# A change to a kernel

A Trainium2 kernel in Tile for eight cores. Each change is traced through the code before it is run; then its result is given, and at the end why.

## The inputs

From the reference program:

~~~python
kernel_name = 'mk_seq_postln_d1_jaxref_r4_942cfd'
~~~

The reference program's inputs, by name, type and shape, before any split over the cores:

~~~text
L0_attn_x: bfloat16 [4, 2048, 256]
L0_attn_sin: bfloat16 [1369, 16]
L0_attn_cos: bfloat16 [1369, 16]
L0_attn_w_qkv: bfloat16 [256, 768]
L0_attn_b_qkv: bfloat16 [768]
L0_attn_w_proj: bfloat16 [256, 256]
L0_attn_b_proj: bfloat16 [256]
L0_ffn_w_gate: bfloat16 [704, 256]
L0_ffn_w_up: bfloat16 [704, 256]
L0_ffn_w_down: bfloat16 [256, 704]
~~~

## The kernel

This version passes the check below.

~~~python
import concourse.bass as bass
import concourse.tile as tile
from concourse import mybir
from concourse.masks import make_identity
F32 = mybir.dt.float32
BF16 = mybir.dt.bfloat16
I32 = mybir.dt.int32
ALU = mybir.AluOpType
ACTF = mybir.ActivationFunctionType
AX = mybir.AxisListType
N_TOK, C, H, DH = 2048, 256, 16, 16
N_ROPE = 1369
PREFIX = N_TOK - N_ROPE
OWN = N_TOK // 2
INTER = 704
GROUP = [list(range(8))]
ALL = ("core_a", "core_b", "hbm")
def input_shard_spec():
    return {
        "L0_attn_x": (("core_a", "core_b"), None, None),
        "L0_ffn_w_gate": (ALL, None),
        "L0_ffn_w_up": (ALL, None),
        "L0_ffn_w_down": (ALL, None),
    }
def kernel(tc, ins, outs):
    nc = tc.nc
    x = ins["L0_attn_x"]
    cos, sin = ins["L0_attn_cos"], ins["L0_attn_sin"]
    w_qkv, b_qkv = ins["L0_attn_w_qkv"], ins["L0_attn_b_qkv"]
    w_proj, b_proj = ins["L0_attn_w_proj"], ins["L0_attn_b_proj"]
    w_gate, w_up, w_down = ins["L0_ffn_w_gate"], ins["L0_ffn_w_up"], ins["L0_ffn_w_down"]
    out = outs[0]
    V, S, G, T, SY = nc.vector, nc.scalar, nc.gpsimd, nc.tensor, nc.sync
    from contextlib import ExitStack
    with ExitStack() as es:
        pool = lambda **k: es.enter_context(tc.tile_pool(**k))
        cst = pool(name="cst", bufs=1)
        dram = pool(name="dram", bufs=1, space=bass.MemoryType.DRAM)
        wk = pool(name="wk", bufs=2)
        pP = pool(name="pP", bufs=12)
        psS = es.enter_context(tc.psum_pool(name="psS", bufs=3))
        psO = es.enter_context(tc.psum_pool(name="psO", bufs=1))
        psM = es.enter_context(tc.psum_pool(name="psM", bufs=1))
        pid = SY.partition_id()
        half = pid % 2
        vpid = V.partition_id()
        vhalf = vpid % 2
        csn = cst.tile([128, 2, 16, DH], BF16, name="csn")
        V.memset(csn[:, 0], 1.0)
        V.memset(csn[:, 1], 0.0)
        p0, j0 = PREFIX // 16, PREFIX % 16
        for i, src in ((0, cos), (1, sin)):
            S.dma_start(
                out=csn[p0 + 1 : 128, i],
                in_=src[16 - j0 : N_ROPE, :].rearrange("(p j) d -> p j d", j=16),
            )
            S.dma_start(out=csn[p0 : p0 + 1, i, j0:16, :], in_=src[0 : 16 - j0, :].unsqueeze(0))
        xn = cst.tile([128, 16, C], BF16, name="xn")
        xv = x[0, :, :].rearrange("(p j) c -> p j c", j=16)
        wqkv = cst.tile([128, 2, 3 * C], BF16, name="wqkv")
        wv_ = w_qkv[:, :].rearrange("(c p) n -> p c n", p=128)
        for q in range(4):
            hf = half if q < 2 else (1 - half)
            SY.dma_start(
                out=xn[:, q * 4 : q * 4 + 4, :],
                in_=xv[:, bass.ds(hf * 8 + (q % 2) * 4, 4), :],
            )
            if q == 0:
                S.dma_start(out=wqkv[:, :, 0 : 2 * C], in_=wv_[:, :, 0 : 2 * C])
        bqkv = cst.tile([1, 3 * C], BF16, name="bqkv")
        S.dma_start(out=bqkv[:], in_=b_qkv[:].unsqueeze(0))
        S.dma_start(out=wqkv[:, :, 2 * C : 3 * C], in_=wv_[:, :, 2 * C : 3 * C])
        bv_bc = cst.tile([128, C], BF16, name="bv_bc")
        SY.dma_start(out=bv_bc[:], in_=b_qkv[2 * C : 3 * C].partition_broadcast(128))
        bp_bc = cst.tile([128, C], BF16, name="bp_bc")
        SY.dma_start(out=bp_bc[:], in_=b_proj[:].partition_broadcast(128))
        wp = cst.tile([128, 2, C], BF16, name="wp")
        SY.dma_start(out=wp[:], in_=w_proj[:, :].rearrange("(c p) n -> p c n", p=128))
        wgu = cst.tile([88, 2, C], BF16, name="wgu")
        SY.dma_start(out=wgu[:, 0, :], in_=w_gate[:, :])
        SY.dma_start(out=wgu[:, 1, :], in_=w_up[:, :])
        wd = cst.tile([32, INTER], BF16, name="wd")
        SY.dma_start(out=wd[:], in_=w_down[:, :])
        es.enter_context(tc.manual_schedule(engines={
            mybir.EngineType.PE, mybir.EngineType.Activation, mybir.EngineType.DVE, mybir.EngineType.Pool}))
        ident = cst.tile([128, 128], BF16, name="ident")
        make_identity(nc, ident[:])
        identf = cst.tile([128, 128], F32, name="identf")
        one1 = cst.tile([1, 1], BF16, name="one1")
        G.memset(one1[:], 1.0)
        warm = cst.tile([1, 1], F32, name="warm")
        S.activation(warm[:], one1[:], ACTF.Exp)
        mhalf = cst.tile([128, 8], F32, name="mhalf")
        xT = [cst.tile([128, 2, 512], BF16, name=f"xT{i}") for i in range(4)]
        Tt = [cst.tile([128, 512], BF16, name=f"Tt{i}") for i in range(4)]
        KT = [[cst.tile([128, 512], BF16, name=f"KT{h}_{i}") for i in range(4)] for h in range(4)]
        QT = [[cst.tile([128, 512], BF16, name=f"QT{h}_{i}") for i in range(2)] for h in range(4)]
        vA = [cst.tile([128, 4, H, 32], BF16, name=f"vA{i}") for i in range(4)]
        tn = [cst.tile([128, 4, 4, 2, DH], BF16, name=f"tn{i}") for i in range(4)]
        bx = cst.tile([128, 8, C], F32, name="bx")
        bias_row = cst.tile([1, 2, H, 32], BF16, name="bias_row")
        wQK = [cst.tile([128, 2, H, 32], BF16, name=f"wqk{i}") for i in range(2)]
        bqk = cst.tile([128, 8], F32, name="bqk")
        def spread(eng, dst, src):
            eng.tensor_copy(dst[..., 0:16], src)
            eng.tensor_scalar(out=dst[..., 16:24], in0=src[..., 8:16], scalar1=-1.0, scalar2=0.0, op0=ALU.mult, op1=ALU.add)
            eng.tensor_copy(dst[..., 24:32], src[..., 0:8])
        for i in range(2):
            b_ = bqkv[:, i * C : (i + 1) * C].rearrange("p (h d) -> p h d", d=DH)
            d_ = bias_row[:, i]
            G.tensor_copy(d_[:, :, 0:16], b_)
            G.tensor_scalar(out=d_[:, :, 16:24], in0=b_[:, :, 8:16], scalar1=-1.0, scalar2=0.0, op0=ALU.mult, op1=ALU.add)
            G.tensor_copy(d_[:, :, 24:32], b_[:, :, 0:8])
        G.tensor_copy(identf[:], ident[:])
        G.memset(mhalf[:], -0.5)
        for k in range(4):
            G.memset(vA[k][:, :, :, 16:32], 0.0)
            G.memset(vA[k][:, :, :, 16:17], 1.0)
        def w_prep(i):
            for c in range(2):
                src = wqkv[:, c, i * C : (i + 1) * C].rearrange("p (h d) -> p h d", d=DH)
                d_ = wQK[i][:, c]
                V.tensor_copy(d_[:, :, 0:16], src)
                V.tensor_scalar(out=d_[:, :, 16:24], in0=src[:, :, 8:16], scalar1=-1.0, scalar2=None, op0=ALU.mult)
                V.tensor_copy(d_[:, :, 24:32], src[:, :, 0:8])
        dup = cst.tile([128, 4, 2, DH], BF16, name="dup")
        idv = ident[:].rearrange("p (g e d) -> p g e d", g=4, e=2)
        for e in range(2):
            V.tensor_tensor(out=dup[:, :, e, :], in0=idv[:, :, 0, :], in1=idv[:, :, 1, :], op=ALU.add)
        def psum(slot, shape, dt, name):
            if slot == "S":
                return psS.tile(shape, dt, name=name, tag="S")
            return psM.tile(shape, dt, name=name, tag="M")
        def tn_build(pc):
            hf = vhalf if pc < 2 else (1 - vhalf)
            for i in range(2):
                V.tensor_copy(
                    tn[pc][:, :, :, i, :],
                    csn[:, i, bass.ds(hf * 8 + (pc % 2) * 4, 4), :].unsqueeze(2).to_broadcast([128, 4, 4, DH]),
                )
        def do_T(pc, eng, slot="S"):
            ps = psum(slot, [128, 4, 128], BF16, "tps")
            for j in range(4):
                T.transpose(ps[:, j, :], tn[pc][:, j].rearrange("p g i d -> p (g i d)"), ident[:])
            f = S.copy if eng == "S" else V.tensor_copy
            f(Tt[pc][:], ps[:].rearrange("p j t -> p (j t)"))
        def do_xT(pc, eng, slot="S"):
            ps = psum(slot, [128, 2, 4, 128], BF16, "xps")
            for j in range(4):
                for c in range(2):
                    T.transpose(ps[:, c, j, :], xn[:, pc * 4 + j, c * 128 : c * 128 + 128], ident[:])
            f = S.copy if eng == "S" else V.tensor_copy
            f(xT[pc][:], ps[:].rearrange("p c j t -> p c (j t)"))
        def qk_mm(i, hg, pc, slot):
            ps = psum(slot, [128, 512], F32, "qkps")
            for c in range(2):
                T.matmul(
                    ps[:], lhsT=wQK[i][:, c, hg * 4 : hg * 4 + 4, :].rearrange("p h e -> p (h e)"),
                    rhs=xT[pc][:, c, :], start=(c == 0), stop=(c == 1),
                )
            return ps
        def do_K(hg, pc, slot="M"):
            ps = qk_mm(1, hg, pc, slot)
            V.scalar_tensor_tensor(
                out=KT[hg][pc][:], in0=ps[:], scalar=bqk[:, 4 + hg : 5 + hg], in1=Tt[pc][:], op0=ALU.add, op1=ALU.mult
            )
        def gen_Q(hg, pc, slot="M", eng="V"):
            ps = qk_mm(0, hg, pc, slot)
            qq = wk.tile([128, 512], BF16, name="qq", tag="qq")
            V.scalar_tensor_tensor(
                out=qq[:], in0=ps[:], scalar=bqk[:, hg : hg + 1], in1=Tt[pc][:], op0=ALU.add, op1=ALU.mult
            )
            yield
            ps2 = psum(slot, [128, 512], F32, "qdps")
            T.matmul(ps2[:], lhsT=dup[:].rearrange("p g e d -> p (g e d)"), rhs=qq[:], start=True, stop=True)
            (S.copy if eng == "S" else V.tensor_copy)(QT[hg][pc][:], ps2[:])
            yield
        def do_V4(pc, slot="S"):
            ps = psum(slot, [128, 4, C], F32, "vps")
            for j in range(4):
                for c in range(2):
                    T.matmul(
                        ps[:, j], lhsT=xT[pc][:, c, j * 128 : j * 128 + 128],
                        rhs=wqkv[:, c, 2 * C : 3 * C], start=(c == 0), stop=(c == 1),
                    )
            V.tensor_tensor(
                out=vA[pc][:, :, :, 0:16], in0=ps[:].rearrange("p j (h d) -> p j h d", d=DH),
                in1=bv_bc[:].rearrange("p (h d) -> p h d", d=DH).unsqueeze(1).to_broadcast([128, 4, H, DH]), op=ALU.add,
            )
        def gen_quant(src, dst, P, nb, tg, half_scale=False):
            am = wk.tile([P, nb], F32, name="am" + tg, tag="am" + tg)
            sc = wk.tile([P, nb], F32, name="sc" + tg, tag="sc" + tg)
            rc = wk.tile([P, nb], F32, name="rc" + tg, tag="rc" + tg)
            v = wk.tile([P, nb, 16], F32, name="v" + tg, tag="v" + tg)
            m = wk.tile([P, nb, 16], F32, name="m" + tg, tag="m" + tg)
            bc = lambda t: t[:].unsqueeze(2).to_broadcast([P, nb, 16])
            V.tensor_reduce(out=am[:], in_=src, axis=AX.X, op=ALU.max, apply_absolute_value=True)
            V.tensor_scalar(out=sc[:], in0=am[:], scalar1=(1.0 / 6.0) * (1 + 4e-7), scalar2=1e-12, op0=ALU.mult, op1=ALU.max)
            V.reciprocal(rc[:], sc[:])
            yield
            V.tensor_tensor(out=v[:], in0=src, in1=bc(rc), op=ALU.mult)
            V.tensor_scalar(out=m[:].bitcast(I32), in0=v[:].bitcast(I32), scalar1=0x7F800000, scalar2=None, op0=ALU.bitwise_and)
            yield
            V.tensor_scalar(out=m[:], in0=m[:], scalar1=1.0, scalar2=1.5 * 2.0**22, op0=ALU.max, op1=ALU.mult)
            V.tensor_tensor(out=v[:], in0=v[:], in1=m[:], op=ALU.add)
            yield
            V.tensor_tensor(out=v[:], in0=v[:], in1=m[:], op=ALU.subtract)
            if half_scale:
                V.tensor_scalar(out=sc[:], in0=sc[:], scalar1=0.5, scalar2=None, op0=ALU.mult)
            V.tensor_tensor(out=dst, in0=v[:], in1=bc(sc), op=ALU.mult)
            yield
        blk = lambda ap: ap.rearrange("p (b e) -> p b e", e=16)
        mine = cst.tile([128, 544], BF16, name="mine")
        every = cst.tile([128, 8, 544], BF16, name="every")
        def gen_weights():
            gq = cst.tile([88, 2, C], BF16, name="gq")
            dq = cst.tile([32, 768], BF16, name="dq")
            V.memset(dq[:, INTER:768], 0.0)
            for i in range(2):
                yield from gen_quant(blk(wgu[:, i, :]), blk(gq[:, i, :]), 88, 16, "w", half_scale=(i == 1))
            yield from gen_quant(blk(wd[:]), blk(dq[:, 0:INTER]), 32, 44, "h")
            ps = psM.tile([128, 544], BF16, name="wps", tag="M")
            for i in range(2):
                for c in range(2):
                    T.transpose(ps[:, (i * 2 + c) * 88 : (i * 2 + c + 1) * 88], gq[:, i, c * 128 : c * 128 + 128], ident[0:88, 0:88])
            for c in range(6):
                T.transpose(ps[:, 352 + c * 32 : 384 + c * 32], dq[:, c * 128 : c * 128 + 128], ident[0:32, 0:32])
            V.tensor_copy(mine[:], ps[:])
            with tc.collective(replica_groups=GROUP, shared_outs=[every[:]], sems=1) as cc:
                (recv,) = cc.sems
                cc.remote_dma_broadcast_einops(every[:], mine[:], remote_sem=recv, repeat="R p f -> S p R f")
                cc.wait_inc(recv, 16, acquire=[every[:]])
            yield
        CH = [(0, 256), (256, 256), (512, 256), (768, 128), (896, 128)]
        steps = []
        for ci, (q0, Q) in enumerate(CH):
            KS = 512 // Q
            for hg in range(4):
                for ktg in range(16 // KS):
                    for pr in range(2):
                        steps.append((ci, q0, Q, hg, ktg * KS, KS, pr))
        NP = len(steps) // 2
        sts, Ps, ops, onat = {}, {}, {}, {}
        def emit_S(i):
            if i >= len(steps):
                return
            ci, q0, Q, hg, kt0, KS, pr = steps[i]
            s = psS.tile([128, 2, 512], F32, name="sT", tag="S")
            qc = q0 % 512
            for k in range(KS):
                for gi in range(2):
                    r = 32 * (2 * pr + gi)
                    kt = kt0 + k
                    T.matmul(
                        s[:, gi, k * Q : (k + 1) * Q],
                        lhsT=KT[hg][kt // 4][r : r + 32, (kt % 4) * 128 : (kt % 4) * 128 + 128],
                        rhs=QT[hg][q0 // 512][r : r + 32, qc : qc + Q], start=True, stop=True,
                    )
            sts[i] = s
        def emit_E(i):
            p = pP.tile([128, 2, 512], BF16, name="pT", tag="P")
            S.activation(p[:], sts.pop(i)[:], ACTF.Exp, scale=0.25)
            Ps[i] = p
        def emit_PV(g):
            ci, q0, Q, hg, kt0, KS, _ = steps[2 * g]
            if kt0 == 0:
                ops[ci, hg] = psO.tile([128, Q], F32, name="oT", tag="O")
            o = ops[ci, hg]
            for k in range(KS):
                for pr in range(2):
                    p = Ps[2 * g + pr]
                    for gi in range(2):
                        h4 = 2 * pr + gi
                        kt = kt0 + k
                        T.matmul(
                            o[32 * h4 : 32 * h4 + 32, :], lhsT=vA[kt // 4][:, kt % 4, hg * 4 + h4, :],
                            rhs=p[:, gi, k * Q : (k + 1) * Q], start=(kt == 0), stop=(kt == 15),
                        )
            del Ps[2 * g], Ps[2 * g + 1]
            return kt0 + KS == 16
        def gen_finish_hg(ci, hg, slot="M"):
            q0, Q = CH[ci]
            nt = Q // 128
            o = ops.pop((ci, hg))
            if hg == 0:
                onat[ci] = wk.tile([128, nt, C], BF16, name="onat", tag="onat")
            osb = wk.tile([128, Q], F32, name="osb", tag="osb")
            V.tensor_copy(osb[:], o[:])
            yield
            ps = psum(slot, [128, nt, 4, 32], F32, "onps")
            for t in range(nt):
                T.transpose(ps[:, t].rearrange("p g e -> p (g e)"), osb[:, t * 128 : t * 128 + 128], identf[:])
            rc = wk.tile([128, nt, 4], F32, name="rcl", tag="rcl")
            V.reciprocal(rc[:], ps[:, :, :, 16])
            V.tensor_tensor(
                out=onat[ci][:, :, hg * 64 : hg * 64 + 64].rearrange("p t (g d) -> p t g d", d=DH),
                in0=ps[:, :, :, 0:16], in1=rc[:].unsqueeze(3).to_broadcast([128, nt, 4, DH]), op=ALU.mult,
            )
            yield
        obs = {}
        def gen_ln(src, dst, nt, tg):
            st6 = wk.tile([128, nt, 6], F32, name="st6" + tg, tag="st6" + tg)
            mv = wk.tile([128, nt, 2], F32, name="mv" + tg, tag="mv" + tg)
            rs = wk.tile([128, nt], F32, name="rs" + tg, tag="rs" + tg)
            for t in range(nt):
                V.bn_stats(st6[:, t], src[:, t])
                V.bn_aggr(mv[:, t], st6[:, t])
            V.tensor_scalar(out=rs[:], in0=mv[:, :, 1], scalar1=1e-5, scalar2=None, op0=ALU.add)
            G.tensor_tensor(out=rs[:], in0=rs[:], in1=mhalf[:, 0:nt], op=ALU.pow)
            yield
            for t in range(nt):
                V.tensor_scalar(
                    out=dst[:, t], in0=src[:, t], scalar1=mv[:, t, 0:1], scalar2=rs[:, t : t + 1], op0=ALU.subtract, op1=ALU.mult
                )
        def gen_ffn(ci, slot="M"):
            q0, Q = CH[ci]
            nt, j = Q // 128, q0 // 128
            on = onat.pop(ci)
            ps = psum(slot, [128, nt, 2, 128], BF16, "otps")
            for t in range(nt):
                for c in range(2):
                    T.transpose(ps[:, t, c, :], on[:, t, c * 128 : c * 128 + 128], ident[:])
            oTb = wk.tile([128, nt, 2, 128], BF16, name="oTb", tag="oTb")
            V.tensor_copy(oTb[:], ps[:])
            yield
            yp = psum(slot, [128, nt, C], F32, "yp")
            for t in range(nt):
                for c in range(2):
                    T.matmul(yp[:, t], lhsT=oTb[:, t, c, :], rhs=wp[:, c, :], start=(c == 0), stop=(c == 1))
            y = wk.tile([128, nt, C], F32, name="y", tag="y")
            V.tensor_tensor(out=y[:], in0=yp[:], in1=bx[:, j : j + nt, :], op=ALU.add)
            x1 = wk.tile([128, nt, C], F32, name="x1", tag="x1")
            yield from gen_ln(y, x1, nt, "a")
            yield
            xq = wk.tile([128, nt, C], BF16, name="xq", tag="xq")
            f_ = lambda a: a[:].rearrange("p t (b e) -> p (t b) e", e=16)
            yield from gen_quant(f_(x1), f_(xq), 128, nt * 16, "x")
            ps = psum(slot, [128, nt, 2, 128], BF16, "xqps")
            for t in range(nt):
                for c in range(2):
                    T.transpose(ps[:, t, c, :], xq[:, t, c * 128 : c * 128 + 128], ident[:])
            xqT = wk.tile([128, nt, 2, 128], BF16, name="xqT", tag="xqT")
            V.tensor_copy(xqT[:], ps[:])
            yield
            obs[ci] = wk.tile([128, nt, C], BF16, name="ob", tag="ob")
            hs = [wk.tile([128, INTER], F32, name="h", tag="h") for _ in range(nt)]
            prev = None
            for t in range(nt):
                h = hs[t]
                for s in range(4):
                    gu = psum(slot, [128, 2, 2, 88], F32, "gu")
                    for i in range(2):
                        for c in range(2):
                            o = (i * 2 + c) * 88
                            T.matmul(
                                gu[:, i], lhsT=xqT[:, t, c, :], rhs=every[:, 2 * s : 2 * s + 2, o : o + 88],
                                start=(c == 0), stop=(c == 1),
                            )
                    th = wk.tile([128, 2, 88], F32, name="th", tag="th")
                    if prev is not None:
                        next(prev, None)
                    yield lambda: S.activation(th[:], gu[:, 0], ACTF.Tanh, scale=0.5)
                    V.scalar_tensor_tensor(out=th[:], in0=th[:], scalar=1.0, in1=gu[:, 0], op0=ALU.add, op1=ALU.mult)
                    V.tensor_tensor(
                        out=h[:, s * 176 : s * 176 + 176].rearrange("p (r n) -> p r n", r=2), in0=th[:], in1=gu[:, 1], op=ALU.mult
                    )
                    yield
                if prev is not None:
                    for _ in prev:
                        yield
                prev = gen_down(ci, t, h, x1, slot)
            for _ in prev:
                yield
            every_o = cst.tile([128, 8, nt, C], BF16, name="every_o", tag="every_o")
            with tc.collective(replica_groups=GROUP, shared_outs=[every_o[:]], sems=1) as cc:
                (recv,) = cc.sems
                cc.remote_dma_broadcast_einops(
                    every_o[:].rearrange("p r t c -> p r (t c)"), obs[ci][:].rearrange("p t c -> p (t c)"),
                    remote_sem=recv, repeat="R p f -> S p R f",
                )
                cc.wait_inc(recv, 16, acquire=[every_o[:]])
            dst = out[:, :, :].rearrange("b (p h j) c -> p b h j c", h=2, p=128)
            for r in range(8):
                SY.dma_start(out=dst[:, r // 2, r % 2, j : j + nt, :], in_=every_o[:, r])
        def gen_down(ci, t, h, x1, slot):
            hq = wk.tile([128, 768], BF16, name="hq", tag="hq")
            V.memset(hq[:, INTER:768], 0.0)
            yield from gen_quant(blk(h[:]), blk(hq[:, 0:INTER]), 128, 44, "h")
            ps = psum(slot, [128, 6, 128], BF16, "hqps")
            for c in range(6):
                T.transpose(ps[:, c, :], hq[:, c * 128 : c * 128 + 128], ident[:])
            hqT = wk.tile([128, 6, 128], BF16, name="hqT", tag="hqT")
            V.tensor_copy(hqT[:], ps[:])
            yield
            y2 = psum(slot, [128, C], F32, "y2")
            for c in range(6):
                T.matmul(
                    y2[:].rearrange("p (r n) -> p r n", r=8), lhsT=hqT[:, c, :], rhs=every[:, :, 352 + c * 32 : 384 + c * 32],
                    start=(c == 0), stop=(c == 5),
                )
            z = wk.tile([128, 1, C], F32, name="z", tag="z")
            V.tensor_tensor(out=z[:, 0], in0=y2[:], in1=x1[:, t], op=ALU.add)
            yield from gen_ln(z, obs[ci][:, t : t + 1], 1, "b")
            yield
        def run(g):
            for fn in g:
                if fn is not None:
                    fn()
        tn_build(0)
        w_prep(1)
        w_prep(0)
        do_T(0, "S")
        do_xT(0, "V")
        bps = psM.tile([128, 8], F32, name="bps", tag="M")
        for i in range(2):
            for hg in range(4):
                T.matmul(
                    bps[:, i * 4 + hg : i * 4 + hg + 1],
                    lhsT=bias_row[:, i, hg * 4 : hg * 4 + 4, :].rearrange("p h e -> p (h e)"),
                    rhs=one1[:], start=True, stop=True,
                )
        V.tensor_copy(bqk[:], bps[:])
        gq0 = gen_Q(0, 0, "S", "S")
        next(gq0)
        do_K(0, 0, "S")
        run(gq0)
        emit_S(0)
        emit_S(1)
        for pc in range(1, 4):
            tn_build(pc)
        for pc in range(1, 4):
            do_T(pc, "V", "M")
            do_xT(pc, "V", "M")
            do_K(0, pc, "M")
            if pc == 1:
                emit_S(2)
        from collections import deque
        early = deque()
        for pc in range(4):
            early.append(lambda pc=pc: do_V4(pc))
        def gen_K(hg):
            for pc in range(4):
                do_K(hg, pc)
                yield
        def gen_misc():
            for j in range(8):
                G.tensor_tensor(out=bx[:, j, :], in0=xn[:, j, :], in1=bp_bc[:], op=ALU.add)
            yield
        bg = deque()
        for hg in range(1, 4):
            bg.append(gen_K(hg))
            bg.append(gen_Q(hg, 0))
        bg.append(gen_misc())
        bg.append(gen_weights())
        for hg in range(4):
            bg.append(gen_Q(hg, 1))
        pri = deque()
        deferred = []
        pend = None
        LAG = 4
        pv_next = 0
        for g in range(NP):
            emit_E(2 * g)
            for fn in deferred:
                fn()
            deferred = []
            emit_E(2 * g + 1)
            emit_S(2 * g + 3)
            emit_S(2 * g + 4)
            lag = LAG if g < NP - 12 else max(1, LAG - (g - (NP - 12)) // 3)
            while pv_next <= g - lag:
                if emit_PV(pv_next):
                    ci, _, _, hg, _, _, _ = steps[2 * pv_next]
                    pri.append(gen_finish_hg(ci, hg))
                    if hg == 3 and ci < len(CH) - 1:
                        bg.append(("ffn", ci))
                pv_next += 1
            if pend is not None:
                next(pend)
                pend = None
            if early and g % 2 == 0:
                early.popleft()()
            if pri:
                try:
                    next(pri[0])
                except StopIteration:
                    pri.popleft()
            nq = 1 if g >= 8 else 1
            while nq > 0 and bg:
                if isinstance(bg[0], tuple):
                    if pri:
                        break
                    bg[0] = gen_ffn(bg[0][1])
                try:
                    fn = next(bg[0])
                    nq -= 1
                    if fn is not None:
                        deferred.append(fn)
                        pend = bg[0]
                except StopIteration:
                    bg.popleft()
        for fn in deferred:
            fn()
        if pend is not None:
            next(pend)
        while bg:
            if isinstance(bg[0], tuple):
                while pri:
                    run(pri.popleft())
                bg[0] = gen_ffn(bg[0][1])
            run(bg.popleft())
        while pv_next < NP:
            if emit_PV(pv_next):
                ci, _, _, hg, _, _, _ = steps[2 * pv_next]
                pri.append(gen_finish_hg(ci, hg, "S"))
            pv_next += 1
        while pri:
            run(pri.popleft())
        run(gen_ffn(len(CH) - 1, "S"))
~~~

## The check

Each version is built for the chip and then run in the instruction-level simulator with its race detector on. The run must end, and the outputs must be finite and agree with the reference within bounds. A version can fail by a data race, a semaphore race, a deadlock, NaN or inf, wrong values, a read of memory that it has not written, or a refusal by the build. The simulator fills memory that was never written with NaN and refuses most reads of bytes that still belong to an earlier tile. Tile gives a tile its slot at its first write; tiles of one tag take their slots in the order in which the code first writes them, while other ready work may be reordered; a deadlock over slots is found when the kernel is built.

## Change 1, to the kernel above

~~~diff
--- before.py
+++ after.py
@@ -37,7 +37,7 @@
         cst = pool(name="cst", bufs=1)
         dram = pool(name="dram", bufs=1, space=bass.MemoryType.DRAM)
         wk = pool(name="wk", bufs=2)
-        pP = pool(name="pP", bufs=12)
+        pP = pool(name="pP", bufs=14)
         psS = es.enter_context(tc.psum_pool(name="psS", bufs=3))
         psO = es.enter_context(tc.psum_pool(name="psO", bufs=1))
         psM = es.enter_context(tc.psum_pool(name="psM", bufs=1))
@@ -165,18 +165,28 @@
                 out=KT[hg][pc][:], in0=ps[:], scalar=bqk[:, 4 + hg : 5 + hg], in1=Tt[pc][:], op0=ALU.add, op1=ALU.mult
             )
         def gen_Q(hg, pc, slot="M", eng="V"):
+            yield ("M", 0.6)
             ps = qk_mm(0, hg, pc, slot)
             qq = wk.tile([128, 512], BF16, name="qq", tag="qq")
             V.scalar_tensor_tensor(
                 out=qq[:], in0=ps[:], scalar=bqk[:, hg : hg + 1], in1=Tt[pc][:], op0=ALU.add, op1=ALU.mult
             )
-            yield
+            yield ("M", 0.6)
             ps2 = psum(slot, [128, 512], F32, "qdps")
             T.matmul(ps2[:], lhsT=dup[:].rearrange("p g e d -> p (g e d)"), rhs=qq[:], start=True, stop=True)
             (S.copy if eng == "S" else V.tensor_copy)(QT[hg][pc][:], ps2[:])
-            yield
-        def do_V4(pc, slot="S"):
-            ps = psum(slot, [128, 4, C], F32, "vps")
+        def do_TX(pc):
+            ps = psS.tile([128, 2, 1024], BF16, name="txps", tag="S")
+            for j in range(4):
+                T.transpose(ps[:, 0, j * 128 : j * 128 + 128], tn[pc][:, j].rearrange("p g i d -> p (g i d)"), ident[:])
+            for j in range(4):
+                for c in range(2):
+                    o = (c * 4 + j) * 128
+                    T.transpose(ps[:, 1, o : o + 128], xn[:, pc * 4 + j, c * 128 : c * 128 + 128], ident[:])
+            V.tensor_copy(Tt[pc][:], ps[:, 0, 0:512])
+            V.tensor_copy(xT[pc][:], ps[:, 1].rearrange("p (c t) -> p c t", c=2))
+        def do_V4(pc):
+            ps = psS.tile([128, 4, C], F32, name="vps", tag="S")
             for j in range(4):
                 for c in range(2):
                     T.matmul(
@@ -187,7 +197,10 @@
                 out=vA[pc][:, :, :, 0:16], in0=ps[:].rearrange("p j (h d) -> p j h d", d=DH),
                 in1=bv_bc[:].rearrange("p (h d) -> p h d", d=DH).unsqueeze(1).to_broadcast([128, 4, H, DH]), op=ALU.add,
             )
+        us = lambda n: (70 + n) / 960.0
         def gen_quant(src, dst, P, nb, tg, half_scale=False):
+            n = nb * 16
+            yield ("D", us(n) + 0.4)
             am = wk.tile([P, nb], F32, name="am" + tg, tag="am" + tg)
             sc = wk.tile([P, nb], F32, name="sc" + tg, tag="sc" + tg)
             rc = wk.tile([P, nb], F32, name="rc" + tg, tag="rc" + tg)
@@ -197,40 +210,42 @@
             V.tensor_reduce(out=am[:], in_=src, axis=AX.X, op=ALU.max, apply_absolute_value=True)
             V.tensor_scalar(out=sc[:], in0=am[:], scalar1=(1.0 / 6.0) * (1 + 4e-7), scalar2=1e-12, op0=ALU.mult, op1=ALU.max)
             V.reciprocal(rc[:], sc[:])
-            yield
+            yield ("D", us(n) + us(n / 2))
             V.tensor_tensor(out=v[:], in0=src, in1=bc(rc), op=ALU.mult)
             V.tensor_scalar(out=m[:].bitcast(I32), in0=v[:].bitcast(I32), scalar1=0x7F800000, scalar2=None, op0=ALU.bitwise_and)
-            yield
+            yield ("D", us(n) + us(n / 2))
             V.tensor_scalar(out=m[:], in0=m[:], scalar1=1.0, scalar2=1.5 * 2.0**22, op0=ALU.max, op1=ALU.mult)
             V.tensor_tensor(out=v[:], in0=v[:], in1=m[:], op=ALU.add)
-            yield
+            yield ("D", 2 * us(n))
             V.tensor_tensor(out=v[:], in0=v[:], in1=m[:], op=ALU.subtract)
             if half_scale:
                 V.tensor_scalar(out=sc[:], in0=sc[:], scalar1=0.5, scalar2=None, op0=ALU.mult)
             V.tensor_tensor(out=dst, in0=v[:], in1=bc(sc), op=ALU.mult)
-            yield
         blk = lambda ap: ap.rearrange("p (b e) -> p b e", e=16)
         mine = cst.tile([128, 544], BF16, name="mine")
         every = cst.tile([128, 8, 544], BF16, name="every")
+        DB = [(0, 128), (128, 256), (256, 352), (352, 480), (480, 608), (608, 704)]
         def gen_weights():
             gq = cst.tile([88, 2, C], BF16, name="gq")
-            dq = cst.tile([32, 768], BF16, name="dq")
-            V.memset(dq[:, INTER:768], 0.0)
+            dq = cst.tile([32, INTER], BF16, name="dq")
             for i in range(2):
-                yield from gen_quant(blk(wgu[:, i, :]), blk(gq[:, i, :]), 88, 16, "w", half_scale=(i == 1))
-            yield from gen_quant(blk(wd[:]), blk(dq[:, 0:INTER]), 32, 44, "h")
+                yield from gen_quant(blk(wgu[:, i, :]), blk(gq[:, i, :]), 88, 16, "x", half_scale=(i == 1))
+            yield from gen_quant(blk(wd[:]), blk(dq[:]), 32, 44, "h")
+            yield ("M", 0.7)
             ps = psM.tile([128, 544], BF16, name="wps", tag="M")
             for i in range(2):
                 for c in range(2):
                     T.transpose(ps[:, (i * 2 + c) * 88 : (i * 2 + c + 1) * 88], gq[:, i, c * 128 : c * 128 + 128], ident[0:88, 0:88])
-            for c in range(6):
-                T.transpose(ps[:, 352 + c * 32 : 384 + c * 32], dq[:, c * 128 : c * 128 + 128], ident[0:32, 0:32])
-            V.tensor_copy(mine[:], ps[:])
+            for c, (a, b) in enumerate(DB):
+                T.transpose(ps[0 : b - a, 352 + c * 32 : 384 + c * 32], dq[:, a:b], ident[0:32, 0:32])
+            V.memset(mine[96:128, :], 0.0)
+            V.tensor_copy(mine[:, 0:352], ps[:, 0:352])
+            for c, (a, b) in enumerate(DB):
+                V.tensor_copy(mine[0 : b - a, 352 + c * 32 : 384 + c * 32], ps[0 : b - a, 352 + c * 32 : 384 + c * 32])
             with tc.collective(replica_groups=GROUP, shared_outs=[every[:]], sems=1) as cc:
                 (recv,) = cc.sems
                 cc.remote_dma_broadcast_einops(every[:], mine[:], remote_sem=recv, repeat="R p f -> S p R f")
                 cc.wait_inc(recv, 16, acquire=[every[:]])
-            yield
         CH = [(0, 256), (256, 256), (512, 256), (768, 128), (896, 128)]
         steps = []
         for ci, (q0, Q) in enumerate(CH):
@@ -240,6 +255,7 @@
                     for pr in range(2):
                         steps.append((ci, q0, Q, hg, ktg * KS, KS, pr))
         NP = len(steps) // 2
+        oT = psO.tile([128, 2, 256], F32, name="oT", tag="O")
         sts, Ps, ops, onat = {}, {}, {}, {}
         def emit_S(i):
             if i >= len(steps):
@@ -264,7 +280,7 @@
         def emit_PV(g):
             ci, q0, Q, hg, kt0, KS, _ = steps[2 * g]
             if kt0 == 0:
-                ops[ci, hg] = psO.tile([128, Q], F32, name="oT", tag="O")
+                ops[ci, hg] = oT[:, (ci * 4 + hg) % 2]
             o = ops[ci, hg]
             for k in range(KS):
                 for pr in range(2):
@@ -273,21 +289,22 @@
                         h4 = 2 * pr + gi
                         kt = kt0 + k
                         T.matmul(
-                            o[32 * h4 : 32 * h4 + 32, :], lhsT=vA[kt // 4][:, kt % 4, hg * 4 + h4, :],
+                            o[32 * h4 : 32 * h4 + 32, 0:Q], lhsT=vA[kt // 4][:, kt % 4, hg * 4 + h4, :],
                             rhs=p[:, gi, k * Q : (k + 1) * Q], start=(kt == 0), stop=(kt == 15),
                         )
             del Ps[2 * g], Ps[2 * g + 1]
             return kt0 + KS == 16
-        def gen_finish_hg(ci, hg, slot="M"):
+        def gen_finish_hg(ci, hg):
             q0, Q = CH[ci]
             nt = Q // 128
             o = ops.pop((ci, hg))
             if hg == 0:
                 onat[ci] = wk.tile([128, nt, C], BF16, name="onat", tag="onat")
+            yield ("D", us(Q))
             osb = wk.tile([128, Q], F32, name="osb", tag="osb")
-            V.tensor_copy(osb[:], o[:])
-            yield
-            ps = psum(slot, [128, nt, 4, 32], F32, "onps")
+            V.tensor_copy(osb[:], o[:, 0:Q])
+            yield ("M", 0.5)
+            ps = psM.tile([128, nt, 4, 32], F32, name="onps", tag="M")
             for t in range(nt):
                 T.transpose(ps[:, t].rearrange("p g e -> p (g e)"), osb[:, t * 128 : t * 128 + 128], identf[:])
             rc = wk.tile([128, nt, 4], F32, name="rcl", tag="rcl")
@@ -296,81 +313,21 @@
                 out=onat[ci][:, :, hg * 64 : hg * 64 + 64].rearrange("p t (g d) -> p t g d", d=DH),
                 in0=ps[:, :, :, 0:16], in1=rc[:].unsqueeze(3).to_broadcast([128, nt, 4, DH]), op=ALU.mult,
             )
-            yield
-        obs = {}
-        def gen_ln(src, dst, nt, tg):
-            st6 = wk.tile([128, nt, 6], F32, name="st6" + tg, tag="st6" + tg)
-            mv = wk.tile([128, nt, 2], F32, name="mv" + tg, tag="mv" + tg)
-            rs = wk.tile([128, nt], F32, name="rs" + tg, tag="rs" + tg)
-            for t in range(nt):
-                V.bn_stats(st6[:, t], src[:, t])
-                V.bn_aggr(mv[:, t], st6[:, t])
-            V.tensor_scalar(out=rs[:], in0=mv[:, :, 1], scalar1=1e-5, scalar2=None, op0=ALU.add)
-            G.tensor_tensor(out=rs[:], in0=rs[:], in1=mhalf[:, 0:nt], op=ALU.pow)
-            yield
-            for t in range(nt):
-                V.tensor_scalar(
-                    out=dst[:, t], in0=src[:, t], scalar1=mv[:, t, 0:1], scalar2=rs[:, t : t + 1], op0=ALU.subtract, op1=ALU.mult
-                )
-        def gen_ffn(ci, slot="M"):
+        obs, left = {}, {}
+        def gen_ln(src, dst, tg):
+            yield ("D", us(256) + 0.3)
+            st6 = wk.tile([128, 6], F32, name="st6" + tg, tag="st6" + tg)
+            mv = wk.tile([128, 2], F32, name="mv" + tg, tag="mv" + tg)
+            rs = wk.tile([128, 1], F32, name="rs" + tg, tag="rs" + tg)
+            V.bn_stats(st6[:], src)
+            V.bn_aggr(mv[:], st6[:])
+            V.tensor_scalar(out=rs[:], in0=mv[:, 1:2], scalar1=1e-5, scalar2=None, op0=ALU.add)
+            G.tensor_tensor(out=rs[:], in0=rs[:], in1=mhalf[:, 0:1], op=ALU.pow)
+            yield ("D", us(256))
+            V.tensor_scalar(out=dst, in0=src, scalar1=mv[:, 0:1], scalar2=rs[:], op0=ALU.subtract, op1=ALU.mult)
+        def send_out(ci):
             q0, Q = CH[ci]
             nt, j = Q // 128, q0 // 128
-            on = onat.pop(ci)
-            ps = psum(slot, [128, nt, 2, 128], BF16, "otps")
-            for t in range(nt):
-                for c in range(2):
-                    T.transpose(ps[:, t, c, :], on[:, t, c * 128 : c * 128 + 128], ident[:])
-            oTb = wk.tile([128, nt, 2, 128], BF16, name="oTb", tag="oTb")
-            V.tensor_copy(oTb[:], ps[:])
-            yield
-            yp = psum(slot, [128, nt, C], F32, "yp")
-            for t in range(nt):
-                for c in range(2):
-                    T.matmul(yp[:, t], lhsT=oTb[:, t, c, :], rhs=wp[:, c, :], start=(c == 0), stop=(c == 1))
-            y = wk.tile([128, nt, C], F32, name="y", tag="y")
-            V.tensor_tensor(out=y[:], in0=yp[:], in1=bx[:, j : j + nt, :], op=ALU.add)
-            x1 = wk.tile([128, nt, C], F32, name="x1", tag="x1")
-            yield from gen_ln(y, x1, nt, "a")
-            yield
-            xq = wk.tile([128, nt, C], BF16, name="xq", tag="xq")
-            f_ = lambda a: a[:].rearrange("p t (b e) -> p (t b) e", e=16)
-            yield from gen_quant(f_(x1), f_(xq), 128, nt * 16, "x")
-            ps = psum(slot, [128, nt, 2, 128], BF16, "xqps")
-            for t in range(nt):
-                for c in range(2):
-                    T.transpose(ps[:, t, c, :], xq[:, t, c * 128 : c * 128 + 128], ident[:])
-            xqT = wk.tile([128, nt, 2, 128], BF16, name="xqT", tag="xqT")
-            V.tensor_copy(xqT[:], ps[:])
-            yield
-            obs[ci] = wk.tile([128, nt, C], BF16, name="ob", tag="ob")
-            hs = [wk.tile([128, INTER], F32, name="h", tag="h") for _ in range(nt)]
-            prev = None
-            for t in range(nt):
-                h = hs[t]
-                for s in range(4):
-                    gu = psum(slot, [128, 2, 2, 88], F32, "gu")
-                    for i in range(2):
-                        for c in range(2):
-                            o = (i * 2 + c) * 88
-                            T.matmul(
-                                gu[:, i], lhsT=xqT[:, t, c, :], rhs=every[:, 2 * s : 2 * s + 2, o : o + 88],
-                                start=(c == 0), stop=(c == 1),
-                            )
-                    th = wk.tile([128, 2, 88], F32, name="th", tag="th")
-                    if prev is not None:
-                        next(prev, None)
-                    yield lambda: S.activation(th[:], gu[:, 0], ACTF.Tanh, scale=0.5)
-                    V.scalar_tensor_tensor(out=th[:], in0=th[:], scalar=1.0, in1=gu[:, 0], op0=ALU.add, op1=ALU.mult)
-                    V.tensor_tensor(
-                        out=h[:, s * 176 : s * 176 + 176].rearrange("p (r n) -> p r n", r=2), in0=th[:], in1=gu[:, 1], op=ALU.mult
-                    )
-                    yield
-                if prev is not None:
-                    for _ in prev:
-                        yield
-                prev = gen_down(ci, t, h, x1, slot)
-            for _ in prev:
-                yield
             every_o = cst.tile([128, 8, nt, C], BF16, name="every_o", tag="every_o")
             with tc.collective(replica_groups=GROUP, shared_outs=[every_o[:]], sems=1) as cc:
                 (recv,) = cc.sems
@@ -380,32 +337,92 @@
                 )
                 cc.wait_inc(recv, 16, acquire=[every_o[:]])
             dst = out[:, :, :].rearrange("b (p h j) c -> p b h j c", h=2, p=128)
+            last = ci == len(CH) - 1
             for r in range(8):
-                SY.dma_start(out=dst[:, r // 2, r % 2, j : j + nt, :], in_=every_o[:, r])
-        def gen_down(ci, t, h, x1, slot):
-            hq = wk.tile([128, 768], BF16, name="hq", tag="hq")
-            V.memset(hq[:, INTER:768], 0.0)
-            yield from gen_quant(blk(h[:]), blk(hq[:, 0:INTER]), 128, 44, "h")
-            ps = psum(slot, [128, 6, 128], BF16, "hqps")
-            for c in range(6):
-                T.transpose(ps[:, c, :], hq[:, c * 128 : c * 128 + 128], ident[:])
+                e = S if last and r % 2 else SY
+                e.dma_start(out=dst[:, r // 2, r % 2, j : j + nt, :], in_=every_o[:, r])
+        def gen_ffn(ci, t, later):
+            q0, Q = CH[ci]
+            nt, j = Q // 128, q0 // 128 + t
+            if t == 0:
+                obs[ci] = wk.tile([128, nt, C], BF16, name="ob", tag="ob")
+                left[ci] = nt
+            yield ("M", us(256))
+            on = onat[ci]
+            ps = psM.tile([128, 2, 128], BF16, name="otps", tag="M")
+            for c in range(2):
+                T.transpose(ps[:, c, :], on[:, t, c * 128 : c * 128 + 128], ident[:])
+            oTb = wk.tile([128, 2, 128], BF16, name="oTb", tag="oTb")
+            V.tensor_copy(oTb[:], ps[:])
+            yield ("M", us(256))
+            yp = psM.tile([128, C], F32, name="yp", tag="M")
+            for c in range(2):
+                T.matmul(yp[:], lhsT=oTb[:, c, :], rhs=wp[:, c, :], start=(c == 0), stop=(c == 1))
+            y = wk.tile([128, C], F32, name="y", tag="y")
+            V.tensor_tensor(out=y[:], in0=yp[:], in1=bx[:, j, :], op=ALU.add)
+            x1 = wk.tile([128, C], F32, name="x1", tag="x1")
+            yield from gen_ln(y[:], x1[:], "a")
+            xq = wk.tile([128, C], BF16, name="xq", tag="xq")
+            yield from gen_quant(blk(x1[:]), blk(xq[:]), 128, 16, "x")
+            yield ("M", us(256))
+            ps = psM.tile([128, 2, 128], BF16, name="xqps", tag="M")
+            for c in range(2):
+                T.transpose(ps[:, c, :], xq[:, c * 128 : c * 128 + 128], ident[:])
+            xqT = wk.tile([128, 2, 128], BF16, name="xqT", tag="xqT")
+            V.tensor_copy(xqT[:], ps[:])
+            h = wk.tile([128, INTER], F32, name="h", tag="h")
+            for s in range(2):
+                yield ("G", 2 * us(352))
+                gu = psS.tile([128, 2, 512], F32, name="gu", tag="S")
+                for i in range(2):
+                    for c in range(2):
+                        o = (i * 2 + c) * 88
+                        T.matmul(
+                            gu[:, i, 0:352], lhsT=xqT[:, c, :], rhs=every[:, 4 * s : 4 * s + 4, o : o + 88],
+                            start=(c == 0), stop=(c == 1),
+                        )
+                def fin(gu=gu, s=s):
+                    th = wk.tile([128, 352], F32, name="th", tag="th")
+                    S.activation(th[:], gu[:, 0, 0:352], ACTF.Tanh, scale=0.5)
+                    V.scalar_tensor_tensor(
+                        out=th[:], in0=th[:], scalar=1.0, in1=gu[:, 0, 0:352], op0=ALU.add, op1=ALU.mult
+                    )
+                    V.tensor_tensor(out=h[:, s * 352 : s * 352 + 352], in0=th[:], in1=gu[:, 1, 0:352], op=ALU.mult)
+                later(fin)
+            yield ("W", 0)
+            hq = wk.tile([128, INTER], BF16, name="hq", tag="hq")
+            yield from gen_quant(blk(h[:]), blk(hq[:]), 128, 44, "h")
+            yield ("M", us(704))
+            ps = psM.tile([128, 6, 128], BF16, name="hqps", tag="M")
+            for c, (a, b) in enumerate(DB):
+                T.transpose(ps[0 : b - a, c, :], hq[:, a:b], ident[:])
             hqT = wk.tile([128, 6, 128], BF16, name="hqT", tag="hqT")
-            V.tensor_copy(hqT[:], ps[:])
-            yield
-            y2 = psum(slot, [128, C], F32, "y2")
-            for c in range(6):
+            for c in (0, 3):
+                V.tensor_copy(hqT[:, c : c + 2, :], ps[:, c : c + 2, :])
+                V.tensor_copy(hqT[0:96, c + 2, :], ps[0:96, c + 2, :])
+            yield ("M", us(256))
+            y2 = psM.tile([128, C], F32, name="y2", tag="M")
+            for c, (a, b) in enumerate(DB):
                 T.matmul(
-                    y2[:].rearrange("p (r n) -> p r n", r=8), lhsT=hqT[:, c, :], rhs=every[:, :, 352 + c * 32 : 384 + c * 32],
-                    start=(c == 0), stop=(c == 5),
+                    y2[:].rearrange("p (r n) -> p r n", r=8), lhsT=hqT[0 : b - a, c, :],
+                    rhs=every[0 : b - a, :, 352 + c * 32 : 384 + c * 32], start=(c == 0), stop=(c == 5),
                 )
-            z = wk.tile([128, 1, C], F32, name="z", tag="z")
-            V.tensor_tensor(out=z[:, 0], in0=y2[:], in1=x1[:, t], op=ALU.add)
-            yield from gen_ln(z, obs[ci][:, t : t + 1], 1, "b")
-            yield
-        def run(g):
-            for fn in g:
-                if fn is not None:
-                    fn()
+            z = wk.tile([128, C], F32, name="z", tag="z")
+            V.tensor_tensor(out=z[:], in0=y2[:], in1=x1[:], op=ALU.add)
+            yield from gen_ln(z[:], obs[ci][:, t], "b")
+            left[ci] -= 1
+            if left[ci] == 0:
+                send_out(ci)
+        class Bg:
+            def __init__(self, make):
+                self.wait = 0
+                self.gen = make(self)
+                self.step()
+            def step(self):
+                self.next = next(self.gen, None)
+            def run(self):
+                while self.next:
+                    self.step()
         tn_build(0)
         w_prep(1)
         w_prep(0)
@@ -420,100 +437,116 @@
                     rhs=one1[:], start=True, stop=True,
                 )
         V.tensor_copy(bqk[:], bps[:])
-        gq0 = gen_Q(0, 0, "S", "S")
-        next(gq0)
+        gq0 = Bg(lambda b: gen_Q(0, 0, "S", "S"))
+        gq0.step()
         do_K(0, 0, "S")
-        run(gq0)
+        gq0.run()
         emit_S(0)
+        tn_build(1)
+        do_TX(1)
         emit_S(1)
-        for pc in range(1, 4):
-            tn_build(pc)
-        for pc in range(1, 4):
-            do_T(pc, "V", "M")
-            do_xT(pc, "V", "M")
-            do_K(0, pc, "M")
-            if pc == 1:
-                emit_S(2)
-        from collections import deque
-        early = deque()
-        for pc in range(4):
-            early.append(lambda pc=pc: do_V4(pc))
+        emit_S(2)
+        do_K(0, 1, "M")
+        early = {0: [lambda: tn_build(2), lambda: do_TX(2), lambda: do_K(0, 2)],
+                 1: [lambda: tn_build(3), lambda: do_TX(3), lambda: do_K(0, 3)],
+                 2: [lambda: do_V4(0)], 4: [lambda: do_V4(1)], 6: [lambda: do_V4(2)], 8: [lambda: do_V4(3)]}
         def gen_K(hg):
             for pc in range(4):
+                yield ("M", us(512))
                 do_K(hg, pc)
-                yield
         def gen_misc():
+            yield ("D", 0)
             for j in range(8):
                 G.tensor_tensor(out=bx[:, j, :], in0=xn[:, j, :], in1=bp_bc[:], op=ALU.add)
-            yield
+        from collections import deque
+        gperiod = 0
+        todo_T = deque()
+        def later_for(b):
+            def later(fn):
+                b.wait += 1
+                def f():
+                    fn()
+                    b.wait -= 1
+                todo_T.append((gperiod + 2, f))
+            return later
         bg = deque()
         for hg in range(1, 4):
-            bg.append(gen_K(hg))
-            bg.append(gen_Q(hg, 0))
-        bg.append(gen_misc())
-        bg.append(gen_weights())
+            bg.append(lambda b, hg=hg: gen_K(hg))
+            bg.append(lambda b, hg=hg: gen_Q(hg, 0))
+        bg.append(lambda b: gen_misc())
+        bg.append(lambda b: gen_weights())
         for hg in range(4):
-            bg.append(gen_Q(hg, 1))
-        pri = deque()
-        deferred = []
-        pend = None
+            bg.append(lambda b, hg=hg: gen_Q(hg, 1))
+        pri, act = [], []
+        def on_pv(g):
+            ci, q0, Q, hg, _, _, _ = steps[2 * g]
+            pri.append(Bg(lambda b: gen_finish_hg(ci, hg)))
+            if hg == 3:
+                for t in range(Q // 128):
+                    bg.append((lambda b, t=t: gen_ffn(ci, t, later_for(b)), pri[-1]))
         LAG = 4
         pv_next = 0
+        credit = 0.0
+        def background(g, mmax):
+            nonlocal credit
+            while len(act) < 2 and bg:
+                e = bg[0]
+                if isinstance(e, tuple):
+                    if e[1].next:
+                        break
+                    e = e[0]
+                bg.popleft()
+                act.append(Bg(e))
+            m_used = g_used = 0
+            for b in list(pri) + list(act):
+                while b.next:
+                    kind, cost = b.next
+                    if kind == "W":
+                        if b.wait:
+                            break
+                        b.step()
+                        continue
+                    if credit <= 0:
+                        break
+                    if kind == "M":
+                        if m_used >= mmax:
+                            break
+                        m_used += 1
+                    elif kind == "G":
+                        if g_used or g + 2 >= NP:
+                            break
+                        g_used += 1
+                    credit -= cost
+                    b.step()
+            pri[:] = [b for b in pri if b.next]
+            act[:] = [b for b in act if b.next]
         for g in range(NP):
+            gperiod = g
             emit_E(2 * g)
-            for fn in deferred:
-                fn()
-            deferred = []
+            while todo_T and todo_T[0][0] <= g:
+                todo_T.popleft()[1]()
             emit_E(2 * g + 1)
             emit_S(2 * g + 3)
             emit_S(2 * g + 4)
             lag = LAG if g < NP - 12 else max(1, LAG - (g - (NP - 12)) // 3)
             while pv_next <= g - lag:
                 if emit_PV(pv_next):
-                    ci, _, _, hg, _, _, _ = steps[2 * pv_next]
-                    pri.append(gen_finish_hg(ci, hg))
-                    if hg == 3 and ci < len(CH) - 1:
-                        bg.append(("ffn", ci))
+                    on_pv(pv_next)
                 pv_next += 1
-            if pend is not None:
-                next(pend)
-                pend = None
-            if early and g % 2 == 0:
-                early.popleft()()
-            if pri:
-                try:
-                    next(pri[0])
-                except StopIteration:
-                    pri.popleft()
-            nq = 1 if g >= 8 else 1
-            while nq > 0 and bg:
-                if isinstance(bg[0], tuple):
-                    if pri:
-                        break
-                    bg[0] = gen_ffn(bg[0][1])
-                try:
-                    fn = next(bg[0])
-                    nq -= 1
-                    if fn is not None:
-                        deferred.append(fn)
-                        pend = bg[0]
-                except StopIteration:
-                    bg.popleft()
-        for fn in deferred:
-            fn()
-        if pend is not None:
-            next(pend)
-        while bg:
-            if isinstance(bg[0], tuple):
-                while pri:
-                    run(pri.popleft())
-                bg[0] = gen_ffn(bg[0][1])
-            run(bg.popleft())
+            for fn in early.pop(g, []):
+                fn()
+            if g >= 2:
+                credit = min(credit + 1.45, 2.0)
+                background(g, 1)
         while pv_next < NP:
             if emit_PV(pv_next):
-                ci, _, _, hg, _, _, _ = steps[2 * pv_next]
-                pri.append(gen_finish_hg(ci, hg, "S"))
+                on_pv(pv_next)
             pv_next += 1
-        while pri:
-            run(pri.popleft())
-        run(gen_ffn(len(CH) - 1, "S"))
+        while todo_T:
+            todo_T.popleft()[1]()
+        while pri or act or bg:
+            credit = 100.0
+            gperiod = 0
+            background(-10, 3)
+            while todo_T:
+                todo_T.popleft()[1]()
~~~

### Trace

1. The diff in order.
 - `pP` goes from 12 to 14 bufs (tag P, 2 KiB per partition each).
 - `gen_Q` now yields `("M", 0.6)` before each half, with no trailing yield.
 - New `do_TX` uses a psS tile of 2 x 1024 BF16 for Tt and xT together. `do_V4` always uses psS.
 - `gen_quant` yields costs before each piece. The weights use tag "x" instead of "w".
 - `dq` shrinks to 704 columns, blocks follow `DB`, and `mine` is filled in parts.
 - `oT` becomes one psO tile of [128, 2, 256] F32, with halves picked by `(ci * 4 + hg) % 2`.
 - `gen_finish_hg`, `gen_ln`, `gen_ffn` and `send_out` are reworked: one token block at a time, `gu` in psS, the tanh part put off through `later`.
 - New class `Bg`. The prologue is reordered, with an `early` dict keyed by g.
 - The main loop is driven by `credit` and `background(g, mmax)`.

2. PSUM space. psS holds 3 slots of 4 KiB (sT is 2 x 512 x 4 bytes, `txps` 2 x 1024 x 2, `vps` 4 x 256 x 4, `gu` 2 x 512 x 4), which is 6 banks. psO holds 2 x 256 x 4 = 2048 bytes, one bank. psM holds one bank, its largest tile being 512 F32. The sum is 8 banks, which fits exactly.

3. Does the shared `oT` bank lose sums? A `start` matmul clears written-bits over the whole bank on its quadrant (the Trainium skill, PSUM page). `steps` orders PV by hg, so one half gets all kt 0..15 before the other half's first `start=(kt == 0)`. At that point the older half is complete; bits are cleared there, data is not. The four h4 outputs sit in four different quadrants. Accumulation is sound. VectorE's `V.tensor_copy(osb[:], o[:, 0:Q])` beside PE writes into the other half touches the same bank of one tile, and the framework serializes such pairs. A half is reused two groups later, 8 trips or more away (Q=128: 4 trips per group), while the osb copy stands first in `pri` and needs only positive credit. Closed.

4. Weight blocks. `DB` has widths 128, 128, 96, 128, 128, 96. For a 96-wide block rows 96..127 of `mine` are covered by `V.memset(mine[96:128, :], 0.0)`, and `tensor_copy(mine[:, 0:352], ...)` comes after it. The transposes of `gq[:, i, 128 columns]` fill all 128 partitions of columns 0..351. Readers use `every[0 : b - a, ...]` and `hqT[0 : b - a, ...]`, and hqT[0:96] is written for c = 2 and 5. Nothing unwritten is read here.

5. The first PV reads. PV(0) is emitted at g = 4 (LAG 4) and reads vA[0]; `do_V4(0)` runs at g = 2. PV(2) at g = 6 reads vA[1], from g = 4. PV(4) at g = 8 reads vA[2], from g = 6. PV(6) at g = 10 reads vA[3], from g = 8. All are in time.

6. The scores of hg = 0. For ci = 0, KS = 512 // 256 = 2, so each hg has 8 ktg x 2 pr = 16 steps. S(0), S(1), S(2) use kt 0..3, which is KT[0][0], and QT[0][0], written by `gq0.run()`. At g = 0, S(4) uses kt 4, KT[0][1], written by `do_K(0, 1, "M")` before the loop. At g = 2, S(8) uses KT[0][2], emitted at g = 0. At g = 4, S(12) uses KT[0][3], emitted at g = 1. In time.

7. The scores of hg = 1. Step 16 is the first with hg = 1. `emit_S(2 * g + 4)` reaches 16 at g = 6. It reads `KT[1][0]` and `QT[1][0][r : r + 32, 0:256]`. Are both written by code emitted earlier? The writers are `gen_K(1)` and `gen_Q(1, 0)`, the first two entries of `bg`, run by `background`.

8. In the main loop `background` is called only under `if g >= 2:` with `mmax` = 1, after the `emit_S` lines of the same trip. A `Bg` runs to its first yield on construction, so it does no work there. The loop runs `list(pri) + list(act)`, where act holds K(1) then Q(1, 0), and `m_used` starts at 0 per call:
 - g = 2: credit 1.45. K(1) is "M" with cost (70 + 512) / 960 = 0.61: `do_K(1, 0)` is emitted and m_used = 1. Its next "M" breaks; Q's "M" breaks on `m_used >= mmax`.
 - g = 3: credit 2.0 after the cap; `do_K(1, 1)`.
 - g = 4: `do_K(1, 2)`.
 - g = 5: `do_K(1, 3)`. The generator ends. Q(1, 0) is still "M" and is refused.
 - g = 6: `emit_S(15)`, `emit_S(16)` come first; only then does background step Q(1, 0), emitting qk_mm and the `qq` write.
 - g = 7: `emit_S(17)`, `emit_S(18)`, then the second half, with the write of `QT[1][0]`.
 `pri` is empty through g = 10, since the first group's last PV(7) comes at g = 11, so nothing else alters this count.

9. Could anything else write QT[1][0] by then? `gq0` is (0, 0) only. `early` contains tn_build, do_TX, do_K(0, ...) and do_V4 only. The `gen_Q(hg, 1)` entries write index 1 and stand later in `bg`. No writer exists. QT[1][0] is its own `cst` tile under its own name, never written before. So S(16) at g = 6 and S(17), S(18) at g = 7 read it before its first write.

10. Check against the old count, which passes: one piece per trip from g = 0 gave K(1) at g = 0..3, then on StopIteration the loop carried on to Q's first half at g = 4 and its second at g = 5, just ahead of S(16) at g = 6. The start at g = 2 costs two trips, and this margin was zero. No semaphore can repair it: dependencies follow the order in which accesses are traced, so the reader precedes the writer.

11. Remaining places briefly. hg = 2 starts with S(32) at g = 14; K(2) runs g = 8..11 and Q(2, 0) needs two more "M" turns at 12 and 13, which `pri`'s finish step can take first, so that read is also at risk. The `gu` slot: three sT are live (2g+2, 2g+3, 2g+4) when gu is asked for, so it waits for E(2g+2), the next ACT work in order; fin at g + 2 comes behind E(2g+4), whose matmuls stand ahead of the next needs. No cycle appears. `fin` reads `every` only through gu, whose collective was emitted earlier in `bg`.

12. Weighing. The read of QT[1][0] at step 16 precedes its first write on every schedule, because it is fixed by emission order. It outranks the possible hg = 2 repeat. Whatever is done with a tile that has no data (refusal, or NaN from unfilled memory into Exp), the first event is a read of never-written memory. The forecast is a failure of that kind.

Verdict before the run: it reads memory that it has not written, or goes out of bounds (chance of passing: 4 in 100).

### Result

The version read memory that it had not written, or went out of bounds.

~~~text
concourse.bass_interp.WorkerFailure: Worker process crashed during simulation: 1 (exit code 1), 2 (exit code 1), 3 (exit code 1), 4 (exit code 1), 5 (exit code 1), 6 (exit code 1), 7 (exit code 1), 8 (exit code 1)
Worker 1 raised RuntimeError: Attempt to read data for sbuf tensor QT1_0_185 (id: 46) accessed memory that's uninitialized
(The other workers' errors are in this exception's `raised`, and on stderr.)
~~~

## Trying a fix

Steps 7 to 10 found this fault: the message's `QT1_0_185` is `QT[1][0]`, read by step 16 at g = 6 while its write is emitted at g = 7. The line `if g >= 2:` costs exactly the two trips missing; background must start at g = 0.

~~~diff
--- before.py
+++ after.py
@@ -536,7 +536,6 @@
             for fn in early.pop(g, []):
                 fn()
-            if g >= 2:
-                credit = min(credit + 1.45, 2.0)
-                background(g, 1)
+            credit = min(credit + 1.45, 2.0)
+            background(g, 1)
         while pv_next < NP:
             if emit_PV(pv_next):
~~~

K(1) now falls at g = 0 to 3 and Q(1, 0) at 4 and 5, before S(16) at 6. Q(2, 0) ends at 12, even with the finish at 11, before S(32) at 14; Q(3, 0) ends at 18, before S(48) at 22. K(1, 2) and K(1, 3) follow do_TX(2) and do_TX(3). No tile grows. The risk left is a hidden fault in the reworked FFN or its slots. Chance of passing: 77 in 100.

The patched version passed the check.

The run confirms that the count from g = 0 closes the read, and it exposes no second fault in the simulator; the patched version was not run on a chip. The patch cures the fault and gives up only the late start. "background must start at g = 0" is false: by the count, allowing two "M" pieces per trip from g = 2, or queuing `gen_Q` before `gen_K`, would also serve (neither was run).

## Why change 1 failed

Dependencies follow the order in which the code issues the accesses, so a read issued before the first write of its tile waits for nothing. Before the change the background loop began at g = 0, which put the last producing piece one trip ahead of its reader. A chip would be harmed: nothing orders the write before the matmul, so it would multiply leftover SBUF bytes.

The trace in hindsight. The forecast of the change was right, and steps 7 to 9 decided it.

Step 11 is false in "K(2) runs g = 8..11": PV(7) at g = 11 puts a finish in `pri`, which takes that trip's "M". K(2) runs at 8, 9, 10, 12 and Q(2, 0) at 13 and 14, so S(32) at g = 14 is certainly early, not merely "at risk". In the patched version Q(2, 0) ends at g = 12, so the same edit mends this too.

Step 11 on the `gu` slot holds only when no earlier `gu` is still held. After a `gu` in the trip before, S(2g+4) takes the slot that E(2g+2) frees, and the new `gu` waits for the earlier `fin` or for E(2g+3).

Step 3's "8 trips or more away" counts start to start. From a group's last PV to the reuse lies one group, 4 trips at Q = 128, fewer as the lag shrinks.

The pass clears steps 3 to 5 in the simulator only, and the `gu` slots when the kernel is built.

To carry over. When a change delays or rations the background work that produces operands for a main loop, count for each operand the trip of its last producing piece against the trip that first issues its reader. Include the order of the two within a trip.
